# A change to a kernel

A Trainium2 kernel in raw Bass. Each change is traced through the code before it is run; then its result is given, and at the end why.

## The kernel

This version passes the check below. Parts that the changes do not touch are left out, as marked.

~~~python
import math
from contextlib import ExitStack
import concourse.bass as bass
from concourse import mybir
F32 = mybir.dt.float32
F32R = mybir.dt.float32r
BF16 = mybir.dt.bfloat16
I32 = mybir.dt.int32
U8 = mybir.dt.uint8
ACT = mybir.ActivationFunctionType
ALU = mybir.AluOpType
AX = mybir.AxisListType
P = 128
EPS = 1e-5
MASKED = -1.0e30
def perceiver_kernel(nc, x, ctx_turned, last_turned, mask, Wq, Wk, Wv, Wo, lWq_turned, lbq, lWk_turned, lbk, lWv, lbv,
                     Wr, br, W1, b1, W2, b2, W3, b3, out):
    B, S, D = x.shape
    JM, C = ctx_turned.shape[2], Wk.shape[0]
    J = JM + 1
    HEADS, HD = 16, D // 16
    GROUPS = HEADS * S // P
# ... lines 23 to 25 left out
    BT = P // S
    TILES = B * S // P
    C2 = C - P
    E = Wr.shape[1]
# ... lines 30 to 37 left out
    HI, LO = 0, 1
    x_rows = x.rearrange("b s d -> (b s) d")
    out_rows = out.rearrange("b s d -> (b s) d")
    with ExitStack() as stack:
# ... lines 42 to 45 left out
        def over(name, place, at, shape, dt=F32):
            return nc.alloc_sbuf_tensor_at(name, shape, dt, offset=address[place] + 4 * at, align_bytes=4)
        def sem(name):
            return stack.enter_context(nc.semaphore(name))
# ... lines 50 to 55 left out
        ps_m = bank("ps_m")
# ... lines 57 to 66 left out
        ident = sb("ident", [P, P])
# ... lines 68 to 72 left out
        lw_qk = over("lw_qk", "area", place23(0, HI), [P, 2, D])
        lw_v = over("lw_v", "area", place23(0, HI) + 2 * D, [P, 2, D + 1])
        lw_turned = over("lw_turned", "area", place23(0, LO), [P, 2, 2, D])
        wq = over("wq", "area", place23(0, HI) + 6 * D, [P, 2, D])
        wo = over("wo", "area", place1(1, HI), [P, 2, D])
        wr = sb("wr", [P, 2, E])
        lbias = sb("lbias", [P, 4])
        lq_bias = sb("lq_bias", [P, 2])
# ... lines 81 to 96 left out
        xt = sb("xt", [P, D])
        xn1 = sb("xn1", [P, D])
        turned0 = over("turned0", "area", place1(1, HI) + 2 * D + BT * J, [P, 3 * P])
# ... lines 100 to 113 left out
        xn2 = sb("xn2", [P, D])
        turned4 = over("turned4", "area", place1(2, HI) + 8 * JM + 2 * GROUPS * P, [P, 4 * P])
        lqk = sb("lqk", [P, 4, P])
        lv = sb("lv", [P, D + 1])
        lprob = sb("lprob", [P, P])
# ... lines 119 to 121 left out
        x3n = sb("x3n", [P, 2 * D])
# ... lines 123 to 131 left out
        before = sb("before", [P, P], BF16)
# ... lines 133 to 139 left out
        first = sb("first", [P, TILES])
# ... lines 141 to 193 left out
        rounded = sem("rounded")
# ... lines 195 to 226 left out
        wq_in = sem("wq_in")
# ... lines 228 to 238 left out
        x_in = sem("x_in")
        xr_in = sem("xr_in")
        ctx_in = [sem(f"ctx_in{i}") for i in range(BT)]
# ... lines 242 to 246 left out
        mask_stored = sem("mask_stored")
        mask_in = [sem(f"mask_in{i}") for i in range(BT)]
        k_filled = sem("k_filled")
# ... lines 250 to 256 stand in the diff
        exp_done = sem("exp_done")
        p_filled = sem("p_filled")
        p_copied = [sem(f"p_copied{i}") for i in range(2)]
# ... lines 260 to 266 left out
        m_filled = sem("m_filled")
        m_emptied = sem("m_emptied")
        fused_filled = sem("fused_filled")
        fused_copied = sem("fused_copied")
        band_done = sem("band_done")
        xn1_done = sem("xn1_done")
        xn2_done = sem("xn2_done")
        x2_kept_done = sem("x2_kept_done")
        xn3_done = sem("xn3_done")
        rows_done = sem("rows_done")
        linv_done = sem("linv_done")
        lexp_done = sem("lexp_done")
# ... lines 279 to 282 left out
        waits_ended = sem("waits_ended")
        out_stored = sem("out_stored")
# ... lines 285 to 295 stand in the diff
            return T + 1 < TILES, 1 <= T <= TILES, 2 <= T <= TILES + 1
# ... lines 297 to 308 stand in the diff
            for q in range(AHEAD):
                step(q, 0, q)
            with eng.Fori(1, SLOTS // AHEAD) as run:
# ... lines 312 to 315 left out
        def follows(i, n):
            return not isinstance(i, int) or i + n < SLOTS
# ... lines 318 to 338 left out
        def _(sp):
            def load_ctx(T, b):
                n = BT * T + b
                sp.dma_start(ctx_raw[:, b, :, :], ctx_turned[n].rearrange("(c p) j -> p c j", p=P)).then_inc(ctx_in[b], 16)
            def load_mask(T, b):
                sp.dma_start(mask_add[:, b, :], mask_dram[bass.ds(BT * T + b, 1), :].to_broadcast([P, J])).then_inc(mask_in[b], 16)
            def load_x(dst, T, s):
                sp.dma_start(dst[:, :], x_rows.rearrange("(t p) d -> t p d", p=P)[T]).then_inc(s, 16)
            load_x(xt, 0, x_in)
            sp.dma_start(wkv[:, 0, 0, :], Wk[0:P, :]).then_inc(k_in, 16)
            sp.dma_start(wkv[0:C2, 0, 1, :], Wk[P:C, :]).then_inc(k_in, 16)
            sp.dma_start(wkv[C2:P, 0, 1, :], Wk[P:C, :]).then_inc(k_in, 16)
            sp.wait_ge(mask_done, 1)
            sp.dma_start(mask_dram, mask_rows[:, :]).then_inc(mask_stored, 16)
            sp.dma_start(wkv[:, 1, 0, :], Wv[0:P, :]).then_inc(v_in, 16)
            sp.dma_start(wkv[0:C2, 1, 1, :], Wv[P:C, :]).then_inc(v_in, 16)
            sp.dma_start(wkv[C2:P, 1, 1, :], Wv[P:C, :]).then_inc(v_in, 16)
            load_ctx(0, 1)
            sp.wait_ge(mask_stored, 16)
            load_mask(0, 0)
            sp.wait_ge(xn1_done, 1)
# ... lines 360 to 364 left out
            for dst, w in ((wo, Wo), (wr, Wr)):
                sp.dma_start(dst[:, :, :], w.rearrange("(c p) n -> p c n", p=P)).then_inc(w_in, 16)
            for dst, w in ((lw_turned[:, 0, :, :], lWq_turned), (lw_turned[:, 1, :, :], lWk_turned), (lw_v[:, :, 0:D], lWv)):
                sp.dma_start(dst, w.rearrange("(c p) n -> p c n", p=P)).then_inc(w_in, 16)
            for i, w in enumerate((lbq, lbk)):
                sp.dma_start(lbias[:, 2 * i:2 * i + 2], w.rearrange("(c p) -> p c", p=P), allow_slow_non_contiguous=True).then_inc(w_in, 16)
# ... lines 371 to 379 stand in the diff
                    load_x(xr, T - 2, xr_in)
                for b in range(BT):
                    n = BT * (T - 1) + b
                    sp.wait_ge(split_done, n + 1)
                    load_ctx(T, b)
                    sp.wait_ge(s_masked, GROUPS * (n + 1))
                    load_mask(T, b)
            ahead(1)
            sp.dma_start(bias_rows[0:E * F1 // P, :], b1.rearrange("e (c p) -> (e c) p", p=P)).then_inc(bias_in, 16)
            sp.dma_start(bias_rows[E * F1 // P:, :], b2.rearrange("e (c p) -> (e c) p", p=P)).then_inc(bias_in, 16)
# ... lines 390 to 397 stand in the diff
            def load_first(e):
                sp.dma_start(w1_raw[:, e % BUFFERS1, :].rearrange("p (k n) -> p k n", n=F1),
                             W1[e].rearrange("(k p) n -> p k n", p=P)).then_inc(w1_in[e % BUFFERS1], 16)
            def load_other(e, piece):
                b, w, n = e % BUFFERS23, W2 if piece < 2 else W3, F2 if piece < 2 else D
                rows_of = slice(piece * F1 // 2, (piece + 1) * F1 // 2) if piece < 2 else slice(0, F2)
                sp.dma_start(w23_raw[:, b, PIECES[piece]].rearrange("p (k n) -> p k n", n=n),
# ... lines 405 to 411 left out
            sp.wait_ge(route, ROUTED)
            for q in range(2):
                sp.wait_ge(slot_in[q], 16)
            for first_matrix, e in LATE:
                before = e - (BUFFERS1 if first_matrix else BUFFERS23)
                last_slot = sp.value_load(slot_end_int[0:1, before:before + 1], min_val=1, max_val=SLOTS) if before >= 0 else None
                if first_matrix:
                    if before >= 0:
                        sp.wait_ge(z1_filled, 2 * last_slot)
                    load_first(e)
                else:
                    for piece in range(3):
                        if before >= 0 and piece == 0:
                            sp.wait_ge(z2_filled, last_slot)
# ... lines 426 to 431 left out
        def _(pool):
# ... lines 433 to 480 left out
            def shift_ctx(T, b):
# ... lines 482 to 485 left out
                g.tensor_tensor(ctx_raw[:, b, :, :], ctx_raw[:, b, :, :],
                                last_ctxT[:, :, bass.ds(n, 1)].to_broadcast([P, 2, JM]), ALU.subtract).then_inc(shifted, 1)
            def split_ctx(T, b):
                n = BT * T + b
                pool.wait_ge(split_hi, n + 1)
                g.tensor_tensor(ctx_parts[:, b % 2, 2:4, :], ctx_raw[:, b, :, :],
                                ctx_parts[:, b % 2, 0:2, :].bitcast(F32), ALU.subtract).then_inc(split_done, 1)
            def place_queries(b):
                g.tensor_tensor(qd[:, b, :, :].rearrange("p c (h s) -> p c h s", h=HP),
                                q[:, :, b * S:(b + 1) * S].unsqueeze(2).to_broadcast([P, 2, HP, S]),
                                head_mask[:, :].unsqueeze(1).unsqueeze(3).to_broadcast([P, 2, HP, S]), ALU.mult).then_inc(qd_done, 1)
            def keep_last_prob(n, k):
                pool.wait_ge(exp_done, GROUPS * (n + 1))
                pool.wait_ge(o_done, n - 1 if not (isinstance(n, int) and n < 2) else 0)
                alone(pool)
                g.tensor_copy(last_prob[:, k % 2, :], prob[:, :, JM:J].rearrange("p g o -> p (g o)")).then_inc(last_prob_kept, 1)
            def scale_of(i, t):
                pool.wait_ge(ln_moments[i], t + 1)
                alone(pool)
                g.tensor_scalar(var_eps[i][:, :], moments[i][:, 1:2], EPS, None, ALU.add).then_inc(ln_eps[i], 1)
                pool.wait_ge(ln_eps[i], t + 1)
                g.tensor_tensor(rstd[i][:, :], var_eps[i][:, :], neg_half[:, :], ALU.pow).then_inc(ln_rstd[i], 1)
            def iteration(T):
                has_q, has_out, has_local = parts(T)
                if isinstance(T, int) and T < 0:
# ... lines 511 to 517 stand in the diff
                    split_ctx(0, 1)
                    for b in range(1, BT):
                        place_queries(b)
                    shift_ctx(0, 2)
# ... lines 522 to 535 stand in the diff
                        split_ctx(*later(T, k, 2))
                    if k == 1 and has_local:
# ... lines 538 to 544 stand in the diff
                            place_queries(b)
                    if in_tiles(T) and exists(T, k + 3):
                        shift_ctx(*later(T, k, 3))
                if isinstance(T, int) and T == 1:
                    g.memset(b3_parts[:, :].bitcast(F32), 0.0).then_inc(b3_zeroed, 1)
                    g.memset(ones_r[:, :].bitcast(F32), 1.0).then_inc(b3_zeroed, 1)
                if isinstance(T, int) and T == TILES - 1:
                    pool.wait_ge(b3_zeroed, 2)
                    pool.wait_ge(b3_in, 32)
                    pool.wait_ge(last_prob_kept, B)
# ... lines 555 to 557 left out
                    g.tensor_tensor(b3_parts[32:33, :], b3_raw[32:33, :], b3_parts[32:33, :].bitcast(F32), ALU.subtract).then_inc(b3_split, 1)
# ... lines 559 to 571 left out
            def lo_xT(i):
                pool.wait_ge(xT_hi_done, i + 1)
                pool.wait_ge(xT_copied, i + 1)
                places, raw = turned_rows(i)
# ... lines 576 to 622 left out
        def _(act):
            a = nc.scalar
            def round_ctx(T, b):
# ... lines 626 to 629 left out
                a.copy(ctx_parts[:, b % 2, 0:2, :], ctx_raw[:, b, :, :]).then_inc(split_hi, 1)
            def exponentials(n, k):
                for g in range(GROUPS):
                    act.wait_ge(s_masked, GROUPS * n + g + 1)
                    a.activation(prob[:, g, :], prob[:, g, :], ACT.Exp, bias=neg_max[:, g:g + 1], scale=-1.0).then_inc(exp_done, 1)
            def copy_k(n):
                act.wait_ge(k_filled, n + 1)
                a.copy(kT[:, :, 0:JM], ps_kv[:, :].rearrange("p (c j) -> p c j", c=2)).then_inc(k_copied, 1)
            def copy_v(n, k):
                act.wait_ge(v_filled, n + 1)
                a.copy(v[:, k % 2, :, :, 0:HD], ps_kv[:, :].rearrange("p (t h e) -> p t h e", t=2, h=HEADS)).then_inc(v_copied, 1)
# ... lines 641 to 658 stand in the diff
                act.wait_ge(xn2_done, T)
                act.wait_ge(m_emptied, turn(T, 4))
                alone(act)
                a.copy(x2_kept[:, :], x2[:, :]).then_inc(x2_kept_done, 1)
            def keep_rows(T):
                act.wait_ge(xn3_done, T - 1)
                act.dma_start(rows_dram.rearrange("(t p) d -> t p d", p=P)[T - 2], x3n[:, :]).then_inc(rows_done, 16)
            def iteration(T):
                has_q, has_out, has_local = parts(T)
                if isinstance(T, int) and T < 0:
# ... lines 669 to 672 left out
                    a.activation(row_inv[:, 0:1], neg_half[:, :], ACT.Exp, bias=neg_half[:, 0:1])
                    act.dma_start(wq[:, :, :], Wq.rearrange("(c p) n -> p c n", p=P)).then_inc(wq_in, 16)
# ... lines 675 to 681 stand in the diff
                    round_ctx(0, 1)
                    copy_v(0, 0)
                    return
                for k in range(BT):
                    n = BT * T + k
                    ahead = in_tiles(T) and exists(T, k + 1)
                    if k == 0 and has_local:
                        local_exponentials(T)
                    if in_tiles(T):
                        exponentials(n, k)
                    if ahead:
# ... lines 693 to 699 stand in the diff
                        keep_x2(T)
                    if ahead:
# ... lines 702 to 705 left out
            def copy_xT(i):
                act.wait_ge(xT_filled, i + 1)
                places, raw = turned_rows(i)
                a.copy(flat3(places[HI]), ps_xT[:, 0:D]).then_inc(xT_hi_done, 1)
                a.copy(flat3(raw[:, :, :]), ps_xT[:, 0:D]).then_inc(xT_copied, 1)
            def copy_z1(i):
                for half in range(2):
                    act.wait_ge(z1_filled, 2 * i + half + 1)
                    a.copy(z1[:, half * F1 // 2:(half + 1) * F1 // 2], ps_z1[half][:, :]).then_inc(z1_copied, 1)
            def copy_y(i, q):
                act.wait_ge(y_filled, i + 1)
                alone(act)
                a.copy(y[:, q, :], ps_y[:, 0:D]).then_inc(y_copied, 1)
            def copy_z2(i):
                act.wait_ge(z2_filled, i + 1)
                a.copy(z2, ps_z2[:, :]).then_inc(z2_copied, 1)
# ... lines 722 to 779 left out
        def _(dve):
            d = nc.vector
            def f32(ap):
                return ap.bitcast(F32)
# ... lines 784 to 786 left out
            def moments_of(i, t, src):
                d.bn_stats(stats[i][:, :], src).then_inc(ln_stats[i], 1)
                dve.wait_ge(ln_stats[i], t + 1)
                alone(dve)
                d.bn_aggr(moments[i][:, :], stats[i][:, :]).then_inc(ln_moments[i], 1)
            def normalise(i, t, src, dst, done):
                dve.wait_ge(ln_rstd[i], t + 1)
                d.tensor_scalar(dst, src, moments[i][:, 0:1], rstd[i][:, 0:1], ALU.subtract, ALU.mult).then_inc(done, 1)
            def mask_scores(T, n, k, groups):
                dve.wait_ge(s_filled, n + 1)
                dve.wait_ge(mask_in[k], 16 * (T + 1))
                dve.wait_ge(last_prob_kept, n)
                alone(dve)
                for r in groups:
                    d.tensor_tensor_reduce(prob[:, r, :], ps_s[r][:, 0:J], mask_add[:, k, :], -(HD ** -0.5), 3.0e38,
                                           ALU.add, ALU.min, neg_max[:, r:r + 1]).then_inc(s_masked, 1)
            def finish_batch(T, k):
# ... lines 804 to 808 left out
                d.tensor_tensor(row_sum[:, :], weighed[:, :, HD:BLOCK].rearrange("p g o -> p (g o)"),
                                last_prob[:, k % 2, :], ALU.add).then_inc(sum_done, 1)
# ... lines 811 to 815 left out
                d.tensor_tensor(attn[:, k, :].rearrange("p (g e) -> p g e", e=HD), weighed[:, :, 0:HD],
                                row_inv[:, :].unsqueeze(2).to_broadcast([P, GROUPS, HD]), ALU.mult).then_inc(o_done, 1)
# ... lines 818 to 820 left out
            def middle(T, k):
                has_q, has_out, has_local = parts(T)
                if k == 0 and (has_q or has_local):
# ... lines 824 to 833 stand in the diff
                        dve.wait_ge(m_filled, turn(T, 2) + 1)
                        x3 = x3n[:, 0:D]
                        dve.wait_ge(rows_done, 16 * t)
# ... lines 837 to 843 stand in the diff
                        last = d.tensor_tensor(lv[:, :], ps_m[:, 0:D + 1], bv_rows[:, :], ALU.add)
                    if has_local:
                        last = d.tensor_tensor(logits[:, :, bass.ds(T - 2, 1)].rearrange("p e o -> p (e o)"), ps_m[:, D + E:D + 2 * E],
                                               br_rows[:, :], ALU.add)
                    last.then_inc(m_emptied, 1)
            def fuse_local_weights(k):
                if k == 2:
                    dve.wait_ge(fused_filled, 1)
                    d.tensor_copy(lw_qk[:, :, :], ps_m[:, :].rearrange("p (c n) -> p c n", c=2)).then_inc(fused_copied, 1)
                else:
                    dve.wait_ge(fused_filled, 2)
                    d.tensor_copy(lq_bias[:, :], ps_m[:, 0:2]).then_inc(fused_copied, 1)
                    d.tensor_copy(lw_v[:, :, D:D + 1].rearrange("p c o -> p (c o)"), ps_m[:, 2:4]).then_inc(fused_copied, 1)
                    d.tensor_copy(bv_rows[:, D:D + 1], ps_m[:, 4:5]).then_inc(fused_copied, 1)
            def add_input(T):
                t = T - 1
                dve.wait_ge(m_filled, turn(T, 3) + 1)
# ... lines 861 to 863 left out
                d.tensor_tensor(x2[:, :], ps_m[:, 0:D], xr[:, :], ALU.add).then_inc(m_emptied, 1)
                dve.wait_ge(m_emptied, turn(T, 3) + 1)
                moments_of(1, t, x2[:, :])
            def end(T, k):
                has_q, has_out, has_local = parts(T)
                if k == 0 and has_out:
                    dve.wait_ge(o_done, BT * T)
                    d.transpose(attn_turned[:, :, :, :].rearrange("p b c s -> p (b c s)"),
                                attn[:, :, :].rearrange("p b d -> p (b d)")).then_inc(attn_turned_done, 1)
                    dve.wait_ge(attn_turned_done, T)
                    d.tensor_tensor(attnT[:, :, :].rearrange("p c (b s) -> p c b s", b=BT),
                                    attn_turned[:, :, :, :].rearrange("p b c s -> p c b s"),
# ... lines 876 to 894 stand in the diff
                    alone(dve)
                    d.tensor_tensor_reduce(lprob[:, :], ps_m[:, 0:P], band_shifted[:, :], -(D ** -0.5), 3.0e38,
                                           ALU.add, ALU.min, lneg_max[:, 0:1]).then_inc(m_emptied, 1)
            def split_first_rows(i, done):
                d.tensor_tensor(wkv_lo[:, i, 0, :], wkv[:, i, 0, :], f32(wkv_hi[:, i, 0, :]), ALU.subtract).then_inc(done, 1)
            def split_last_rows(i, done):
                d.tensor_tensor(wkv_hi[C2:P, i, 1, :], wkv[C2:P, i, 1, :], f32(wkv_hi[C2:P, i, 1, :]), ALU.subtract).then_inc(done, 1)
            def iteration(T):
                has_q, has_out, has_local = parts(T)
                first = isinstance(T, int) and T < 0
                if first:
                    dve.wait_ge(x_in, 16)
                    moments_of(0, 0, xt[:, :])
                    dve.wait_ge(mask_bytes_in, 16)
                    d.tensor_scalar(mask_rows[:, :], mask_bytes[:, :], 1.0, -MASKED, ALU.subtract, ALU.mult).then_inc(mask_done, 1)
                    normalise(0, 0, xt[:, :], xn1[:, :], xn1_done)
                    dve.wait_ge(wk_rounded, 1)
                    split_first_rows(0, wk_split)
                    middle(T, 0)
                    split_last_rows(0, wk_split)
                    dve.wait_ge(wv_rounded, 1)
                    split_first_rows(1, wv_split)
                    split_last_rows(1, wv_split)
# ... lines 918 to 950 stand in the diff
            steps = [0]
            def then(ins):
# ... lines 953 to 962 left out
            dve.wait_ge(m_emptied, turn(TILES + 1, 6) + 1)
# ... lines 964 to 1015 left out
            for first_matrix, e in EARLY + LATE:
                w, raw, buffers, w_in_buffer, ready = ((w1, w1_raw, BUFFERS1, w1_in, w1_ready) if first_matrix else
                                                      (w23, w23_raw, BUFFERS23, w23_in, w23_ready))
                b = e % buffers
                pieces = [(w_in_buffer[b], slice(0, COLS1))] if first_matrix else zip(w_in_buffer[b], PIECES)
                for n, (piece_in, columns) in enumerate(pieces):
                    dve.wait_ge(piece_in, 16 * (e // buffers + 1))
                    if not first_matrix and e == 1 and n == 0:
                        dve.wait_ge(b3_split, 1)
# ... lines 1025 to 1041 stand in the diff
            chunks = lambda hi, lo: ((0, hi, 0), (1, hi, 1), (2, hi, 0), (3, hi, 1), (0, lo, 0))
            def keys(n, buffer):
                pe.wait_ge(split_done, n + 1)
# ... lines 1045 to 1057 left out
            def scores(n, k):
                pe.wait_ge(k_copied, n + 1)
                pe.wait_ge(qd_done, n + 1)
                pe.wait_ge(s_masked, GROUPS * n)
# ... lines 1062 to 1081 left out
            def transpose_probs(n, jt):
# ... lines 1083 to 1086 left out
                for g in range(GROUPS):
                    if jt == 0:
                        pe.wait_ge(exp_done, GROUPS * n + g + 1)
                    last = t.transpose(ps_p[:, g * P:(g + 1) * P], prob[:, g, jt * P:(jt + 1) * P], ident[:, :])
                last.then_inc(p_filled, 1)
            def keep_clock(n):
                for _ in range(n):
                    t.transpose(ps_s[0][:, 0:P], ident[:, :], ident[:, :])
            def my_turn(T, e):
                pe.wait_ge(m_emptied, turn(T, e))
# ... lines 1097 to 1150 stand in the diff
                                            start=(n == 0), stop=(n == 1))
                else:
                    pe.wait_ge(fused_copied, 1)
                    for column, w, b in ((0, 1, 0), (2, 0, 2)):
                        for c in range(2):
                            for n in range(2):
                                t.matmul(ps_m[:, column + c:column + c + 1], lw_turned[:, w, n, c * P:(c + 1) * P], lbias[:, b + n:b + n + 1],
                                         start=(n == 0), stop=(n == 1))
                    for n in range(2):
                        last = t.matmul(ps_m[:, 4:5], lbias[:, n:n + 1].to_broadcast([P, P]), lbias[:, 2 + n:3 + n],
                                        start=(n == 0), stop=(n == 1))
# ... lines 1162 to 1170 stand in the diff
                    if isinstance(T, int) and T == 1:
                        pe.wait_ge(w_in, 16 * 9)
                    pe.wait_ge(attnT_done, T)
# ... lines 1174 to 1183 stand in the diff
                last.then_inc(m_filled, 1)
                if isinstance(T, int) and T >= TILES:
                    keep_clock(9)
            def last_rows():
                pe.wait_ge(last_in, 16)
                for half in range(2):
                    for c, rows_c in ((0, P), (1, C2)):
                        last = t.matmul(ps_o[:, half * B:(half + 1) * B], wkv[0:rows_c, 1, c, half * P:(half + 1) * P],
                                        last_ctxT[0:rows_c, c, :], start=(c == 0), stop=(c == 1))
                last.then_inc(last_step, 1)
            def iteration(T):
                first = isinstance(T, int) and T < 0
# ... lines 1196 to 1204 stand in the diff
                    keys(0, 0)
                    keep_clock(4)
                    return
# ... lines 1208 to 1235 stand in the diff
                        transpose_probs(n, 1)
                    if isinstance(T, int) and T == 0 and k >= 2:
                        fuse_local_weights(k)
# ... lines 1239 to 1244 left out
            t.matmul(ps_m[:, 0:n_et], before[:, :], chosen_flat, start=True, stop=True)
            t.matmul(ps_m[:, n_et:2 * n_et], ones_bf[:, :], chosen_flat, start=True, stop=True).then_inc(chosen_counted, 1)
            t.transpose(ps_s[3][:, 0:n_b], bias_rows[:, :], ident[0:n_b, 0:n_b]).then_inc(bias_turned, 1)
            for T in range(TILES):
                pe.wait_ge(rows_matched, T // 4 + 1)
# ... lines 1250 to 1256 stand in the diff
            def turn_x(i, run, q):
                pe.wait_ge(slot_in[q], 16 * (run + 1))
                pe.wait_ge(xT_copied, i)
                for c in range(2):
                    last = t.transpose(ps_xT[:, c * P:(c + 1) * P], slot_x[:, q, D + c * P:D + (c + 1) * P], ident[:, :])
                last.then_inc(xT_filled, 1)
            def layer1_half(i, e, half, products):
                places, _ = turned_rows(i)
# ... lines 1265 to 1340 left out
            def slot(i, run, q):
# ... lines 1342 to 1345 left out
                if follows(i, 2):
                    ahead = expert_of(i + 2)
# ... lines 1348 to 1389 left out
~~~

## The check

Each version is built for the chip and then run in the instruction-level simulator with its race detector on. The run must end, and the outputs must be finite and agree with the reference within bounds. A version can fail by a data race, a semaphore race, a deadlock, NaN or inf, wrong values, a read of memory that it has not written, or a refusal by the build. The simulator fills memory that was never written with NaN and refuses most reads of bytes that still belong to an earlier tile.

## Change 1, to the kernel above

~~~diff
--- before.py
+++ after.py
@@ -250,7 +250,6 @@
         k_copied = sem("k_copied")
         v_filled = sem("v_filled")
         v_copied = sem("v_copied")
-        x3_done = sem("x3_done")
         qd_done = sem("qd_done")
         s_filled = sem("s_filled")
         s_masked = sem("s_masked")
@@ -285,11 +284,13 @@
         def alone(eng):
             eng.sem_inc(waits_ended, 1)
         def turn(T, e):
-            if isinstance(T, int) and T < 1:
-                return 2 * (T + 1) + {0: 0, 2: 1}[e]
+            if isinstance(T, int) and T < 2:
+                return 2 * (T + 1) + {0: 0, 1: 1, 3: 2, 4: 3, 5: 4, 6: 5, 7: 6}[e]
             if isinstance(T, int) and T == TILES + 1:
-                return 7 * T - 3 + e // 2
-            return 7 * T - 3 + {0: 0, 3: 1, 2: 2, 4: 3, 5: 4, 6: 5, 7: 6}[e]
+                return 8 * T - 7 + {0: 0, 2: 1, 5: 2, 6: 3}[e]
+            if isinstance(T, int) and T >= TILES - 1:
+                return 7 * T + TILES - 6 + {0: 0, 3: 1, 2: 2, 4: 3, 5: 4, 6: 5, 7: 6}[e]
+            return 8 * T - 5 + {0: 0, 1: 1, 3: 2, 2: 3, 4: 4, 5: 5, 6: 6, 7: 7}[e]
         def parts(T):
             if not isinstance(T, int):
                 return True, True, True
@@ -297,12 +298,14 @@
         def over_tiles(eng, iteration):
             for T in (-1, 0, 1):
                 iteration(T)
-            with eng.Fori(2, TILES - 1) as T:
+            with eng.Fori(2, TILES - 2) as T:
                 iteration(T)
-            for T in (TILES - 1, TILES, TILES + 1):
+            for T in (TILES - 2, TILES - 1, TILES, TILES + 1):
                 iteration(T)
         def in_tiles(T):
             return not isinstance(T, int) or 0 <= T < TILES
+        def next_rows(T):
+            return 0 <= T + 2 < TILES if isinstance(T, int) else True
         def exists(T, k):
             return not isinstance(T, int) or 0 <= BT * T + k < B
         def over_slots(eng, step):
@@ -371,9 +374,9 @@
             sp.dma_start(bv_rows[:, 0:D], lbv.rearrange("(o n) -> o n", o=1).to_broadcast([P, D])).then_inc(w_in, 16)
             sp.dma_start(br_rows[:, :], br.rearrange("(o n) -> o n", o=1).to_broadcast([P, E])).then_inc(w_in, 16)
             def ahead(T):
-                if not (isinstance(T, int) and T == 1):
-                    sp.wait_ge(xn1_done, T)
-                    load_x(xt, T, x_in)
+                if not (isinstance(T, int) and T + 1 >= TILES):
+                    sp.wait_ge(xn1_done, T + 1)
+                    load_x(xt, T + 1, x_in)
                 if not (isinstance(T, int) and T < 3):
                     sp.wait_ge(m_emptied, turn(T - 2, 3) + 1)
                 if not (isinstance(T, int) and T < 2):
@@ -390,8 +393,10 @@
             for row in (0, 32):
                 sp.dma_start(b3_raw[row:row + 1, :], b3.rearrange("(o e) d -> o (e d)", o=1)).then_inc(b3_in, 16)
             ahead(2)
-            with sp.Fori(3, TILES) as T:
+            ahead(3)
+            with sp.Fori(4, TILES - 1) as T:
                 ahead(T)
+            ahead(TILES - 1)
             for T in (TILES - 2, TILES - 1):
                 sp.wait_ge(m_emptied, turn(T, 3) + 1)
                 load_x(xr, T, xr_in)
@@ -511,7 +516,7 @@
                     scale_of(0, 0)
                     shift_ctx(0, 0)
                     split_ctx(0, 0)
-                    pool.wait_ge(m_emptied, turn(T, 2) + 1)
+                    pool.wait_ge(m_emptied, turn(T, 1) + 1)
                     place_queries(0)
                     shift_ctx(0, 1)
                     scale_of(0, 1)
@@ -522,14 +527,14 @@
                     return
                 for k in range(BT):
                     n = BT * T + k
-                    if k == 0 and has_q and not (isinstance(T, int) and T == 0):
-                        scale_of(0, T + 1)
                     if k == 3 and has_out:
                         pool.wait_ge(m_emptied, turn(T, 6) + 1)
                         alone(pool)
                         g.tensor_scalar(band_shifted[:, :], band[:, :], lv[:, D:D + 1], None, ALU.add).then_inc(band_done, 1)
                     if in_tiles(T):
                         keep_last_prob(n, k)
+                    if k == 3 and next_rows(T):
+                        scale_of(0, T + 2)
                     if k == 1 and has_out:
                         scale_of(1, T - 1)
                     if in_tiles(T) and exists(T, k + 2):
@@ -538,7 +543,7 @@
                         scale_of(2, T - 2)
                     if has_q and k >= 1:
                         if k == 1:
-                            pool.wait_ge(m_emptied, turn(T, 2) + 1)
+                            pool.wait_ge(m_emptied, turn(T, 1) + 1)
                         for b in range(0 if k == 1 else k, k + 1):
                             if in_tiles(T):
                                 pool.wait_ge(s_filled, BT * T + b + 1)
@@ -641,18 +646,13 @@
             def copy_probT(n):
                 act.wait_ge(p_filled, 2 * n + 2)
                 a.copy(probT[:, 1, :], ps_p[:, :]).then_inc(p_copied[1], 1)
-            def middle(T, k):
-                has_q, has_out, has_local = parts(T)
-                if k == 1 and has_q:
-                    act.wait_ge(m_filled, turn(T, 2) + 1)
-                    if not (isinstance(T, int) and T < 0):
-                        act.wait_ge(qd_done, BT * (T + 1))
-                    if has_local:
-                        act.wait_ge(x3_done, T - 1)
-                        alone(act)
-                    a.copy(q[:, :, :].rearrange("p c s -> p (c s)"), ps_m[:, 0:2 * P]).then_inc(m_emptied, 1)
+            def copy_q(T):
+                act.wait_ge(m_filled, turn(T, 1) + 1)
+                if not (isinstance(T, int) and T < 0):
+                    act.wait_ge(qd_done, BT * (T + 1))
+                a.copy(q[:, :, :].rearrange("p c s -> p (c s)"), ps_m[:, 0:2 * P]).then_inc(m_emptied, 1)
             def local_exponentials(T):
-                act.wait_ge(m_emptied, turn(T - 1, 7) + 1)
+                act.wait_ge(m_emptied, turn(T, 0))
                 a.activation(lprob[:, :], lprob[:, :], ACT.Exp, bias=lneg_max[:, 0:1], scale=-1.0,
                              accum_out=lrow_sum[:, 0:1]).then_inc(lexp_done, 1)
             def keep_x2(T):
@@ -675,7 +675,7 @@
                     act.wait_ge(k_in, 16 * 3)
                     a.copy(wkv_hi[:, 0, :, :], wkv[:, 0, :, :]).then_inc(wk_rounded, 1)
                     round_ctx(0, 0)
-                    middle(T, 1)
+                    copy_q(T)
                     act.wait_ge(v_in, 16 * 3)
                     a.copy(wkv_hi[:, 1, :, :], wkv[:, 1, :, :]).then_inc(wv_rounded, 1)
                     copy_k(0)
@@ -693,7 +693,8 @@
                         copy_k(n + 1)
                     if in_tiles(T) and exists(T, k + 2):
                         round_ctx(*later(T, k, 2))
-                    middle(T, k)
+                    if k == 0 and has_q:
+                        copy_q(T)
                     if k == 2 and has_local:
                         keep_rows(T)
                     if k == 3 and has_out:
@@ -824,10 +825,9 @@
                     dve.wait_ge(m_filled, turn(T, 0) + 1)
                     lo, hi = (0 if has_q else 2 * P), (3 * P if has_local else 2 * P)
                     d.tensor_copy(turned0[:, lo:hi], ps_m[:, lo:hi]).then_inc(m_emptied, 1)
-                if k == 2 and (has_out or has_local):
+                if k == 2 and has_out:
                     dve.wait_ge(m_filled, turn(T, 4) + 1)
-                    lo, hi = (0 if has_out else 2 * P), (4 * P if has_local else 2 * P)
-                    d.tensor_copy(turned4[:, lo:hi], ps_m[:, lo:hi]).then_inc(m_emptied, 1)
+                    d.tensor_copy(turned4[:, 0:2 * P], ps_m[:, 0:2 * P]).then_inc(m_emptied, 1)
                 if k == 1 and has_local:
                         t = T - 2
                         dve.wait_ge(linv_done, t + 1)
@@ -837,7 +837,7 @@
                         dve.wait_ge(x2_kept_done, t + 1)
                         alone(dve)
                         d.scalar_tensor_tensor(out=x3, in0=ps_m[:, 2 * P:4 * P], scalar=lrow_inv[:, 0:1], in1=x2_kept[:, :],
-                                               op0=ALU.mult, op1=ALU.add).then_inc(x3_done if has_q else m_emptied, 1)
+                                               op0=ALU.mult, op1=ALU.add).then_inc(m_emptied, 1)
                 if k == 3 and (has_out or has_local):
                     dve.wait_ge(m_filled, turn(T, 6) + 1)
                     if has_out:
@@ -876,19 +876,20 @@
                                     last_vT[:, :, bass.ds(BT * (T - 1), BT)].unsqueeze(3).to_broadcast([P, 2, BT, S]),
                                     ALU.add).then_inc(attnT_done, 1)
                 if k == 1 and has_local:
-                    if has_q:
-                        dve.wait_ge(x3_done, T - 1)
-                    else:
-                        dve.wait_ge(m_emptied, turn(T, 2) + 1)
+                    dve.wait_ge(m_emptied, turn(T, 2) + 1)
                     moments_of(2, T - 2, x3n[:, 0:D])
                 if k == 1 and has_out:
                     normalise(1, T - 1, x2[:, :], xn2[:, :], xn2_done)
-                if k == 2 and has_out:
+                if k == 2 and (has_out or has_local):
                     if isinstance(T, int) and T == 1:
                         dve.wait_ge(w_in, 16 * 9)
                     dve.wait_ge(m_filled, turn(T, 5) + 1)
-                    d.tensor_tensor(lqk[:, 0:2, :], ps_m[:, 0:2 * P].rearrange("p (w s) -> p w s", w=2),
-                                    lq_bias[:, :].unsqueeze(2).to_broadcast([P, 2, P]), ALU.add).then_inc(m_emptied, 1)
+                    if has_out:
+                        last = d.tensor_tensor(lqk[:, 0:2, :], ps_m[:, 0:2 * P].rearrange("p (w s) -> p w s", w=2),
+                                               lq_bias[:, :].unsqueeze(2).to_broadcast([P, 2, P]), ALU.add)
+                    if has_local:
+                        last = d.tensor_copy(turned4[:, 2 * P:4 * P], ps_m[:, 2 * P:4 * P])
+                    last.then_inc(m_emptied, 1)
                 if k == 3 and has_out:
                     dve.wait_ge(m_filled, turn(T, 7) + 1)
                     dve.wait_ge(band_done, T)
@@ -918,33 +919,42 @@
                     return
                 for k in range(BT):
                     n = BT * T + k
-                    if k == 0 and has_q:
-                        dve.wait_ge(x_in, 16 * (T + 2))
-                        moments_of(0, T + 1, xt[:, :])
-                    if k == 2 and has_local:
-                        normalise(2, T - 2, x3n[:, 0:D], x3n[:, D:2 * D], xn3_done)
+                    opening = isinstance(T, int) and T == 0 and k == 0
+                    if opening:
+                        dve.wait_ge(x_in, 32)
+                        moments_of(0, 1, xt[:, :])
                     if k == 1 and has_local:
                         dve.wait_ge(lexp_done, T - 1)
                         d.reciprocal(lrow_inv[:, :], lrow_sum[:, :]).then_inc(linv_done, 1)
+                    at = 3 if opening else 2
                     if in_tiles(T):
-                        mask_scores(T, n, k, range(3))
+                        mask_scores(T, n, k, range(at))
                     if k == 2:
                         middle(T, k)
-                    if k == 0 and has_q:
-                        normalise(0, T + 1, xt[:, :], xn1[:, :], xn1_done)
+                    if opening:
+                        normalise(0, 1, xt[:, :], xn1[:, :], xn1_done)
                     if in_tiles(T):
-                        mask_scores(T, n, k, range(3, 4))
+                        mask_scores(T, n, k, range(at, GROUPS))
+                    if k == 0:
+                        middle(T, k)
+                    if k == 2 and has_local:
+                        normalise(2, T - 2, x3n[:, 0:D], x3n[:, D:2 * D], xn3_done)
                     if k == 1 and has_out:
                         add_input(T)
                     if isinstance(T, int) and T == 0 and k == 0:
                         last_rows()
                     if not first and exists(T, k - 1) and not (isinstance(T, int) and BT * T + k > B):
                         finish_batch(T if k else T - 1, (k - 1) % BT)
-                    if k != 2:
+                    if k % 2:
                         middle(T, k)
+                    if k == 3 and next_rows(T):
+                        dve.wait_ge(x_in, 16 * (T + 3))
+                        moments_of(0, T + 2, xt[:, :])
                     if in_tiles(T):
                         copy_probT(n)
                     end(T, k)
+                    if k == 3 and next_rows(T):
+                        normalise(0, T + 2, xt[:, :], xn1[:, :], xn1_done)
                     if isinstance(T, int) and T == 0 and k >= 2:
                         fuse_local_weights(k)
             over_tiles(dve, iteration)
@@ -1025,17 +1035,19 @@
                     early = (e, None if first_matrix else n) in ROUNDED_EARLY
                     if early:
                         dve.wait_ge(early_rounded, ROUNDED_EARLY.index((e, None if first_matrix else n)) + 1)
-                    quarter = (columns.stop - columns.start) // 4
-                    for at in range(columns.start, columns.stop, quarter):
-                        part = slice(at, at + quarter)
+                    for at in range(columns.start, columns.stop, 512):
+                        part = slice(at, at + 512)
                         if not early:
                             d.tensor_copy(w[:, b, HI, part], raw[:, b, part]).then_inc(rounded, 1)
                             k += 1
                             dve.wait_ge(rounded, k)
-                        d.tensor_tensor(w[:, b, LO, part], raw[:, b, part], f32(w[:, b, HI, part]), ALU.subtract).then_inc(rounded, 1)
-                        k += 1
-                        dve.wait_ge(rounded, k)
-                    dve.sem_inc(ready, 1)
+                        last = d.tensor_tensor(w[:, b, LO, part], raw[:, b, part], f32(w[:, b, HI, part]), ALU.subtract)
+                        if at + 512 == columns.stop:
+                            last.then_inc(ready, 1)
+                        elif early:
+                            last.then_inc(rounded, 1)
+                            k += 1
+                            dve.wait_ge(rounded, k)
         @block.tensor
         def _(pe):
             t = nc.tensor
@@ -1097,54 +1109,58 @@
             def middle(T, k):
                 has_q, has_out, has_local = parts(T)
                 last = None
-                if k == 0 and (has_q or has_local):
-                    my_turn(T, 0)
-                    if isinstance(T, int) and T == 1:
-                        pe.wait_ge(fused_copied, 4)
-                    if has_q:
-                        pe.wait_ge(xn1_done, T + 2)
-                        for c in range(2):
-                            last = t.transpose(ps_m[:, c * P:(c + 1) * P], xn1[:, c * P:(c + 1) * P], ident[:, :])
-                    if has_local:
-                        pe.wait_ge(lexp_done, T - 1)
-                        last = t.transpose(ps_m[:, 2 * P:3 * P], lprob[:, :], ident[:, :])
-                if k == 1 and (has_q or has_local):
+                if k == 0 and has_local:
+                    if not has_q:
+                        my_turn(T, 0)
+                    pe.wait_ge(lexp_done, T - 1)
+                    last = t.transpose(ps_m[:, 2 * P:3 * P], lprob[:, :], ident[:, :])
+                if k == 1 and has_local:
                     my_turn(T, 2)
-                    if isinstance(T, int) and T < 0:
-                        pe.wait_ge(wq_in, 16)
-                    if has_q:
-                        for half in range(2):
-                            for c in range(2):
-                                last = t.matmul(ps_m[:, half * P:(half + 1) * P], wq[:, c, half * P:(half + 1) * P],
-                                                turned0[:, c * P:(c + 1) * P], start=(c == 0), stop=(c == 1))
-                    if has_local:
-                        last = t.matmul(ps_m[:, 2 * P:4 * P], turned0[:, 2 * P:3 * P], lv[:, 0:D], start=True, stop=True)
-                if k == 2 and (has_out or has_local):
+                    last = t.matmul(ps_m[:, 2 * P:4 * P], turned0[:, 2 * P:3 * P], lv[:, 0:D], start=True, stop=True)
+                if k == 2 and has_out:
                     my_turn(T, 4)
-                    if has_out:
-                        pe.wait_ge(xn2_done, T)
-                        for c in range(2):
-                            last = t.transpose(ps_m[:, c * P:(c + 1) * P], xn2[:, c * P:(c + 1) * P], ident[:, :])
-                    if has_local:
-                        pe.wait_ge(xn3_done, T - 1)
-                        for c in range(2):
-                            last = t.transpose(ps_m[:, (2 + c) * P:(3 + c) * P], x3n[:, D + c * P:D + (c + 1) * P], ident[:, :])
-                if k == 3 and (has_out or has_local):
-                    my_turn(T, 6)
-                    if has_out:
-                        for c in range(2):
-                            last = t.matmul(ps_m[:, 0:D + 1], turned4[:, c * P:(c + 1) * P], lw_v[:, c, :], start=(c == 0), stop=(c == 1))
-                    if has_local:
-                        for c in range(2):
-                            last = t.matmul(ps_m[:, D + E:D + 2 * E], turned4[:, (2 + c) * P:(3 + c) * P], wr[:, c, :], start=(c == 0), stop=(c == 1))
+                    pe.wait_ge(xn2_done, T)
+                    for c in range(2):
+                        last = t.transpose(ps_m[:, c * P:(c + 1) * P], xn2[:, c * P:(c + 1) * P], ident[:, :])
+                if k == 3 and has_out:
+                    if not has_local:
+                        my_turn(T, 6)
+                    for c in range(2):
+                        last = t.matmul(ps_m[:, 0:D + 1], turned4[:, c * P:(c + 1) * P], lw_v[:, c, :], start=(c == 0), stop=(c == 1))
                 if last is not None:
                     last.then_inc(m_filled, 1)
                     if isinstance(T, int) and T >= TILES:
                         keep_clock(9)
+            def turn_next_rows(T):
+                _, _, has_local = parts(T)
+                my_turn(T, 0)
+                if isinstance(T, int) and T == 1:
+                    pe.wait_ge(fused_copied, 4)
+                pe.wait_ge(xn1_done, T + 2)
+                for c in range(2):
+                    last = t.transpose(ps_m[:, c * P:(c + 1) * P], xn1[:, c * P:(c + 1) * P], ident[:, :])
+                if not has_local:
+                    last.then_inc(m_filled, 1)
+            def queries(T):
+                if isinstance(T, int) and T < 0:
+                    pe.wait_ge(wq_in, 16)
+                my_turn(T, 1)
+                for half in range(2):
+                    for c in range(2):
+                        last = t.matmul(ps_m[:, half * P:(half + 1) * P], wq[:, c, half * P:(half + 1) * P],
+                                        turned0[:, c * P:(c + 1) * P], start=(c == 0), stop=(c == 1))
+                last.then_inc(m_filled, 1)
+            def router_logits(T):
+                _, has_out, _ = parts(T)
+                my_turn(T, 6)
+                for c in range(2):
+                    last = t.matmul(ps_m[:, D + E:D + 2 * E], turned4[:, (2 + c) * P:(3 + c) * P], wr[:, c, :], start=(c == 0), stop=(c == 1))
+                if not has_out:
+                    last.then_inc(m_filled, 1)
             def fuse_local_weights(k):
                 if k == 2:
                     pe.wait_ge(w_in, 16 * 9)
-                    pe.wait_ge(m_emptied, turn(0, 2) + 1)
+                    pe.wait_ge(m_emptied, turn(0, 1) + 1)
                     for c in range(2):
                         for n in range(2):
                             last = t.matmul(ps_m[:, c * D:(c + 1) * D], lw_turned[:, 0, n, c * P:(c + 1) * P], lw_turned[:, 1, n, :],
@@ -1162,9 +1178,7 @@
                 last.then_inc(fused_filled, 1)
             def end(T, k):
                 has_q, has_out, has_local = parts(T)
-                if not has_out:
-                    return
-                if k == 0:
+                if not (has_out or k == 2 and has_local):
                     return
                 my_turn(T, 2 * k + 1)
                 if k == 1:
@@ -1174,10 +1188,15 @@
                     for c in range(2):
                         last = t.matmul(ps_m[:, 0:D], attnT[:, c, :], wo[:, c, :], start=(c == 0), stop=(c == 1))
                 if k == 2:
-                    for half in range(2):
+                    if has_out:
+                        for half in range(2):
+                            for c in range(2):
+                                last = t.matmul(ps_m[:, half * P:(half + 1) * P], lw_qk[:, c, half * P:(half + 1) * P],
+                                                turned4[:, c * P:(c + 1) * P], start=(c == 0), stop=(c == 1))
+                    if has_local:
+                        pe.wait_ge(xn3_done, T - 1)
                         for c in range(2):
-                            last = t.matmul(ps_m[:, half * P:(half + 1) * P], lw_qk[:, c, half * P:(half + 1) * P],
-                                            turned4[:, c * P:(c + 1) * P], start=(c == 0), stop=(c == 1))
+                            last = t.transpose(ps_m[:, (2 + c) * P:(3 + c) * P], x3n[:, D + c * P:D + (c + 1) * P], ident[:, :])
                 if k == 3:
                     for c in range(2):
                         last = t.matmul(ps_m[:, 0:P], lqk[:, c, :], turned4[:, c * P:(c + 1) * P], start=(c == 0), stop=(c == 1))
@@ -1196,9 +1215,9 @@
                 if first:
                     pe.wait_ge(consts, 3)
                     keep_clock(16)
-                    middle(T, 0)
+                    turn_next_rows(T)
                     keep_clock(10)
-                    middle(T, 1)
+                    queries(T)
                     keep_clock(3)
                     pe.wait_ge(consts, 6)
                     pe.wait_ge(wk_split, 2)
@@ -1208,28 +1227,39 @@
                 for k in range(BT):
                     n = BT * T + k
                     ahead = in_tiles(T) and exists(T, k + 1)
+                    has_q, has_out, has_local = parts(T)
                     if in_tiles(T):
                         scores(n, k)
+                    if k == 0 and has_q and not (isinstance(T, int) and T == 0):
+                        turn_next_rows(T)
+                    if k == 1:
+                        end(T, k)
+                    if k == 2:
+                        middle(T, k)
+                    if k == 3 and has_local:
+                        router_logits(T)
                     if isinstance(T, int) and T == 0 and k == 0:
                         pe.wait_ge(wv_split, 2)
                         values(0, 0)
                         last_rows()
                     if isinstance(T, int) and T == 0 and k == 1:
                         pe.wait_ge(last_copied, 1)
-                    if not first and exists(T, k - 1) and not (isinstance(T, int) and BT * T + k > B):
+                    if exists(T, k - 1) and not (isinstance(T, int) and BT * T + k > B):
                         weigh(T if k else T - 1, (k - 1) % BT)
-                    if k == 1:
-                        end(T, k)
-                    if k > 1:
+                    if k == 3 or k == 0:
                         middle(T, k)
                     if ahead:
                         keys(n + 1, (k + 1) % 2)
-                    if k < 2:
+                    if k == 0 and isinstance(T, int) and T == 0:
+                        turn_next_rows(T)
+                    if k == 1:
                         middle(T, k)
                     if k > 1:
                         end(T, k)
                     if in_tiles(T):
                         transpose_probs(n, 0)
+                    if k == 0 and has_q:
+                        queries(T)
                     if ahead:
                         values(n + 1, (k + 1) % 2)
                     if in_tiles(T):
@@ -1250,7 +1280,7 @@
                 last = t.matmul(ps_m[:, 0:2 * SLOTS], in_row[:, T, :], in_slot_tokens[:, T, :, :].rearrange("p w s -> p (w s)"),
                                 start=(T == 0), stop=(T == TILES - 1))
             last.then_inc(tokens_found, 1)
-            keep_clock(20)
+            keep_clock(34)
             PRODUCTS = ((HI, HI), (HI, LO), (LO, HI))
             def weight(w, buffer, part, at, n):
                 return w[:, bass.ds(buffer, 1), part, at:at + n].rearrange("p o n -> p (o n)")
~~~

### Trace

1. Hunks, in order.
 - Semaphore `x3_done` goes.
 - `turn` is renumbered: event 1 (queries) is new, and 8 uses of `ps_m` per full tile.
 - `over_tiles` peels `TILES - 2`; `next_rows` is new.
 - sp `ahead` loads `xt` with tile T+1; its loop becomes 4..TILES-2 with both ends peeled.
 - Pool: `scale_of(0, T + 2)` at k=3; event 1 replaces 2.
 - ACT: `copy_q` at k=0; `local_exponentials` waits on `turn(T, 0)`.
 - DVE: `turned4` is filled in two places; x3 increments `m_emptied`; moments and normalise of tile T+2 move to k=3; `middle(T, 0)` moves earlier.
 - DVE weights: parts of 512, and `ready` sits on the last subtraction.
 - PE: `middle` is divided into `turn_next_rows`, `queries`, `router_logits`, with a new order; `keep_clock(34)`.

2. `turn`, by number.
 - T=-1 gives 0,1; T=0 gives 2,3. T=1 starts at 4 with seven events (0,1,3,4,5,6,7), ending at 10.
 - T=2 starts at 8*2-5=11, eight events; T=3 starts at 19.
 - At TILES-1, `7 * T + TILES - 6` is 8T-5, which continues the loop's numbering. Without queries there are seven events, so TILES starts at 8*TILES-6, the formula's value.
 - Seven more reach 8*TILES+1, and `8 * T - 7` at TILES+1 equals that. Its four keys 0,2,5,6 match a tile with only `has_local`.
 - No missing key is asked: event 2 needs `has_local` (T>=2), and event 1 needs `has_q`, false from TILES-1.

3. Is `m_filled` incremented exactly once per event?
 - Event 0: `turn_next_rows` increments only `if not has_local`; otherwise `middle(T, 0)` does. T=0 and 1 use the first, T=2 the second, TILES-1 only the second with its own `my_turn(T, 0)`.
 - Event 6: `router_logits` increments only `if not has_out`; otherwise `middle(T, 3)` does.
 - Event 5 at TILES+1 is let through by `k == 2 and has_local`.
 - Counts agree with step 2.

4. PE order within T>=2.
 - k=0 is 0 then 1. k=1 is `end` (3), then `middle` (2). k=2 is `middle` (4), then `end` (5). k=3 is `router_logits` and `middle` (6), then `end` (7).
 - That is the dictionary order 0,1,3,2,4,5,6,7. Each opens with `my_turn`, so one use of the bank is emptied before the next is written. The two halves of events 0, 5 and 6 are both PE work in program order, with accumulation groups closed one after another, and matmuls complete in program order.

5. Start-up: can DVE `middle(0, 0)`, now before `last_rows()`, deadlock?
 - It waits for `m_filled` 3, from `turn_next_rows(0)` after `values(0, 0)`, `last_rows` and `keys(1, 1)`. The printed PE `last_rows` waits only on `last_in`.
 - `xn1_done` 2 comes from the opening `normalise(0, 1, ...)`, issued earlier on DVE; its `ln_rstd` comes from Pool's kept `scale_of(0, 1)`, fed by the opening moments.
 - `queries(0)` then waits for `m_emptied` 3, and `copy_q(0)` for `m_filled` 4 and `qd_done` 4, all four placements of which stand in Pool's first pass. No cycle appears.

6. Fused weights. PE k=2 of T=0 waits for `turn(0, 1) + 1` = 4, met by `copy_q(0)`. `turn_next_rows(1)` waits for `fused_copied` 4 (1+3) before writing `ps_m`. DVE normalises tile 2 just before its last fuse; that needs `scale_of(0, 2)` and `x_in` 48, neither of which depends on the fuse.

7. `xt` and `xn1`.
 - `ahead(1)` loads tile 2 after `xn1_done` 2, `ahead(2)` tile 3 after 3, and `ahead(TILES-2)` tile TILES-1; `ahead(TILES-1)` loads none. DVE asks `16 * (T + 3)` for tile T+2, the (T+3)th load. Each load follows the normalise that last read `xt`, so no two are in flight.
 - `xn1` is overwritten at k=3, after DVE saw `m_filled` for event 0 in `middle(T, 0)`.
 - Does sp block too long? `ahead(T+1)` needs `xn1_done` T+2, made at the end of DVE iteration T-1, and supplies data for T. It closes.

8. Pool at k=3.
 - `scale_of(0, T + 2)` blocks until DVE's k=3 moments. Before those, DVE needs `finish_batch(T, 2)` and event 6. Pool already has its band addition and `keep_last_prob` queued ahead of the scale.
 - The later `place_queries(3)` serves the next tile only. No cycle.

9. Removed `x3_done` waits.
 - The ACT wait kept x3's read of the bank apart from the copy; queries now have their own turn.
 - Moments of x3n wait for `m_emptied` at `turn(T, 2) + 1`, incremented by x3 itself. `keep_x2` at `turn(T, 4)` is still past event 2, so `x2_kept` is read before it is replaced.

10. `turned4` and x3n.
 - The high half is written in `end(T, 2)`; `router_logits` reads it after `my_turn(T, 6)`. The previous reader was confirmed by event 6 of T-1.
 - The transposes of x3n wait for `xn3_done`, T-1; DVE's normalise at k=2 precedes `end(T, 2)`, and PE `end(T, 2)` holds up nothing it needs. ACT's `keep_rows` waits for the same increment. x3n is overwritten only after `rows_done`.
 - `turned0`'s readers are confirmed by later `m_filled` values.

11. Queries. `copy_q(T)` overwrites q after `qd_done` 4(T+1), every placement of the present tile. Pool places the next tile after `turn(T, 1) + 1` and `s_filled` for that qd slot. PE `queries` waits on DVE `middle(T, 0)`, which itself waits only on work PE issued before.

12. Weight parts.
 - The sizes F1, F2 and `PIECES` are defined in omitted lines. `load_other` gives W2 pieces F1/256*F2 columns and W3 F2/128*D; with half of F1 and F2 each fitting a 512-wide bank, the likely sizes are multiples of 512.
 - Does `ready` on the last subtraction cover earlier LO parts without increments? The Trainium skill's VectorE queue is strict FIFO, and its completion hazard concerns a following read without a wait. For non-early parts each later HI copy is awaited, and the final HI is awaited before its subtraction. The subtraction that carries `ready` therefore follows every earlier LO write on the same pipe. `k` rises only with a `rounded` increment, so those waits are reachable.

13. `keep_clock(34)` repeats a write to `ps_s[0]`; only its count changes. New operands are fp32 SBUF and PSUM accesses of kinds already used; each VectorE instruction has at most one PSUM tensor.

14. Weighing: no certain fault was found. The riskiest new access is `xn1` rewritten a tile earlier, at k=3; `dve.wait_ge(m_filled, turn(T, 0) + 1)` closes it. The residual risk is in omitted column sizes and the increments dropped from LO writes. The forecast is a pass.

Verdict before the run: it passes the check (chance of passing: 84 in 100).

### Result

The version passed the check. It also gave the right result on a Trainium2 chip.

## Why change 1 passed

A near version failed with a data race:

~~~text
PsumBankConflict: PSUM bank conflict (core 0): DVE READ(ps_m) and the earlier PE WRITE(ps_m) both use PSUM bank 7, partitions 0-31, and nothing orders them: the earlier instruction is PE instruction #333 and engine DVE is only synchronized with PE instructions through #323.
Prior Instruction I-5261 :  PE Matmult out=[dt.float32@ps_m_set+128:[[512, 128], [1, 128]]] in=[dt.float32@ident_set:[[128, 128], [1, 128]], dt.float32@xn1_set+128:[[256, 128], [1, 128]]] start_tensor_calc=True stop_tensor_calc=True is_transpose=True tile_size=(128, 128) tile_position=(0, 0)  update:S[m_filled]++1
[cut]
~~~

From that version to this one:

~~~diff
--- before.py
+++ after.py
@@ -1135,4 +1135,6 @@
                 _, _, has_local = parts(T)
                 my_turn(T, 0)
+                if isinstance(T, int) and T == 1:
+                    pe.wait_ge(fused_copied, 4)
                 pe.wait_ge(xn1_done, T + 2)
                 for c in range(2):
~~~

The easiest place to break was the first reuse of `ps_m` after the fused-weight work of T=0. Those products are signalled by `fused_filled` and `fused_copied`, outside the `m_emptied` count. So `my_turn(1, 0)` asks only for 4, which `copy_q(0)` already reaches. The next gate, `pe.wait_ge(xn1_done, T + 2)`, asks for 3. DVE makes it with `normalise(0, T + 2, ...)` at k=3 of T=0, which stands just before `fuse_local_weights(k)`. Neither gate covers the last three fuse copies.

`pe.wait_ge(fused_copied, 4)` does: 1 copy at k=2 plus 3 at k=3. The change moved this line from `middle` into `turn_next_rows`.

The near version lacks only that wait and the `if` that guards it. Its message names a PE transpose of `xn1` into `ps_m` that increments `m_filled`, and a DVE read synchronized only through PE #323, before #333. The message as shown, cut, does not print the DVE instruction; it is likely one of the copies after `fused_filled` 2. The missing order follows from the code; that engines must not meet in one PSUM bank and quadrant is stated by the Trainium skill's PSUM page and agrees with the message.

The trace in hindsight. The forecast was right. Step 6 decided it: "waits for `fused_copied` 4 (1+3) before writing `ps_m`", which is the order the near version lost; it also notes that tile 2 is normalised "just before its last fuse".

The recount agrees: T=1 holds 4 to 10, T=2 starts at 11, TILES at 8*TILES-6, TILES+1 at 8*TILES+1.

Step 14 ranked the rewrite of `xn1` as riskiest; the near run shows a break at step 6's place.

Step 12 guessed that the piece sizes are multiples of 512, since F1, F2 and `PIECES` are left out. Step 7 leans on the unprinted load of tile 1. The pass settles both doubts for these shapes, and the chip run gave the right result.

To carry over. When a change splits or moves the code that writes a shared PSUM bank, list uses of that bank signalled outside its main turn counter, and check that the next writer still waits for their readers.
